# A change to a kernel

A Trainium2 kernel in raw Bass. Each change is traced through the code before it is run; then its result is given, and at the end why.

## The inputs

From the reference program:

~~~python
kernel_name = 'mk_prb_d1_jaxref_r8_e04012'
_drawn_inputs = setup_inputs
def setup_inputs(seed: int=0):
    np.random.seed(seed)
    _w = jnp.asarray
    def _L0_attn_setup():
        import jax, jax.numpy as jnp
        import numpy as np
        import math
        B, T, C = (4, 256, 128)
        N_HEAD = 16
        HEAD_DIM = C // N_HEAD
        key = jax.random.key(seed)
        k1, k2, k3, k4, k5 = jax.random.split(key, 5)
        s = 1.0 / math.sqrt(C)
        return {'x': jax.random.normal(k1, (B, T, C), dtype=jnp.float32), 'W_attn': jax.random.normal(k2, (3 * C, C), dtype=jnp.float32) * s, 'b_attn': jax.random.normal(k3, (3 * C,), dtype=jnp.float32) * 0.02, 'W_proj': jax.random.normal(k4, (C, C), dtype=jnp.float32) * s, 'b_proj': jax.random.normal(k5, (C,), dtype=jnp.float32) * 0.02}
    _L0_attn_in = _L0_attn_setup()
    def _L0_ffn_setup():
        import jax, jax.numpy as jnp
        import numpy as np
        N_EXPERT_CAPACITY = 2
        key = jax.random.key(seed)
        k1, k2, k3, k4 = jax.random.split(key, 4)
        B, S, D, E, F = (8, 128, 128, 8, 256)
        x = jax.random.normal(k1, (B, S, D), dtype=jnp.float32)
        choice_w = jax.random.uniform(k2, (E, D), dtype=jnp.float32, minval=-1.0, maxval=1.0) * (1.0 / np.sqrt(D))
        w1 = jax.random.uniform(k3, (E, D, F), dtype=jnp.float32, minval=-1.0, maxval=1.0) * (1.0 / np.sqrt(D))
        w2 = jax.random.uniform(k4, (E, F, D), dtype=jnp.float32, minval=-1.0, maxval=1.0) * (1.0 / np.sqrt(F))
        return {'x': x, 'choice_w': choice_w, 'w1': w1, 'w2': w2}
    _L0_ffn_in = _L0_ffn_setup()
    _d = {'L0_attn_x': _L0_attn_in['x'], 'L0_attn_W_attn': _L0_attn_in['W_attn'], 'L0_attn_b_attn': _L0_attn_in['b_attn'], 'L0_attn_W_proj': _L0_attn_in['W_proj'], 'L0_attn_b_proj': _L0_attn_in['b_proj'], 'L0_ffn_choice_w': _L0_ffn_in['choice_w'], 'L0_ffn_w1': _L0_ffn_in['w1'], 'L0_ffn_w2': _L0_ffn_in['w2']}
    _x0 = _d['L0_attn_x']
    _d['L0_attn_x'] = jax.random.normal(jax.random.fold_in(jax.random.key(seed), 1), (1, 2048, 128), dtype=_x0.dtype)
    del _x0
    return _d
def setup_inputs(seed=0):
    import zlib
    import numpy as np
    out = dict(_drawn_inputs(seed))
    spreads = {}
    factors = {'L0_attn_b_proj': 3.02}
    for name, (base, spread) in spreads.items():
        noise = np.random.default_rng([zlib.crc32(name.encode()), seed]).standard_normal(out[name].shape)
        drawn = base * np.exp(spread * noise) if base else spread * noise
        out[name] = jnp.asarray(drawn.astype(out[name].dtype))
    for name, factor in factors.items():
        out[name] = (out[name] * factor).astype(out[name].dtype)
    return out
~~~

## The kernel

This version passes the check below. Parts that the changes do not touch are left out, as marked.

~~~python
from contextlib import ExitStack
import concourse.bass as bass
from concourse import mybir
F32 = mybir.dt.float32
BF16 = mybir.dt.bfloat16
I32 = mybir.dt.int32
U32 = mybir.dt.uint32
F16 = mybir.dt.float16
ALU = mybir.AluOpType
ACT = mybir.ActivationFunctionType
AX = mybir.AxisListType
def block_kernel(nc, x, w_attn, b_attn, w_proj, b_proj, choice_w, w1, w2, out):
    T, C = x.shape[1], x.shape[2]
    P = 128
    NT = T // P
    H = 16
    D = C // H
    E, F = choice_w.shape[0], w1.shape[2]
    FH = F // P
    TOPK = T * 2 // E
    N = 512
    NC = T // N
    PIECES = [(0, N), (N, T)]
    TPC = N // P
    HG = 4
    G = H // HG
    SCALE = 1.0 / float(D) ** 0.5
    EPS = 1e-5
    BITS = 30
    INF = 3.0e38
    BOUND_LIMIT = 35.0 / SCALE / 1.02
    K_PART = [0, 0, 0, 1, 1, 2]
    Q_PART = [2, 0, 1, 0, 1, 0]
    ROWS = D * len(K_PART)
    NSH = 3
    KR = ROWS + NSH
    HALF = P // 2
    STEPS = []
    for _c in range(NC):
        _d = TPC * _c
        STEPS += [(_c, [(j, 0, N, 0)], []) for j in range(_d)]
        STEPS += [(_c, [(_d, 0, N, 0)], [0]),
                  (_c, [(_d + 1, P, N - P, 0), (_d + 3, N - P, P, N - P)], [0, N - P]),
                  (_c, [(_d + 2, 2 * P, 2 * P, 0)], [0])]
    NS = len(STEPS)
    HALF_STEP = [k for k in range(NS) if STEPS[k][1][0][2] == N // 2]
    CHUNK_END = [max(k for k in range(NS) if STEPS[k][0] == c) for c in range(NC)]
    CHUNK_START = [0] + [k + 1 for k in CHUNK_END[:-1]]
    FIRST_OF_KEYS = [CHUNK_END[c] - 2 for c in range(NC)]
    UNITS = [(k, p) for k in range(NS) for p in ([(0, 1)] if k in HALF_STEP else [(0,), (1,)])]
    NU = len(UNITS)
    FIRST_UNIT = [min(u for u in range(NU) if UNITS[u][0] == k) for k in range(NS)]
    LAST_UNIT = [max(u for u in range(NU) if UNITS[u][0] == k) for k in range(NS)]
    MASKS = [sum(len(UNITS[u:v]) for u, v in
                 [(FIRST_UNIT[i], LAST_UNIT[i] + 1) for i in range(k + 1) if STEPS[i][2]]) for k in range(NS)]
    SB = 3
    PB = 4
    LEAD = SB
    XB = 4
    SLOT_TILES = TOPK // P
    NO_SLOT = 4096.0
    RADIX = 2
    NV = (1 << RADIX) - 1
    ROUNDS = BITS // RADIX
    SEL_AT = ROUNDS + 1
    RANK_AT = SEL_AT + 1
    PACK_AT = RANK_AT + 1
    LIST_AT = PACK_AT + NT + 1
    def clear_of_half(at):
        k = at % NS
        return at + 1 if k in HALF_STEP else at - 1 if k + 1 in HALF_STEP else at
    EXPERT_AT, EXPERT_APART = LIST_AT + 5, 12
    TURNS = {}
    for _e in range(E):
        _x, _h0, _h1, _y0, _y1 = [clear_of_half(EXPERT_AT + EXPERT_APART * _e + d) for d in (0, 2, 4, 8, 10)]
        assert _h1 + 2 < _y0 < _y1 < G * NS and _h0 + 2 < _y0
        for _at, _turn in ((_x, ("x", 0)), (_h0, ("h", 0)), (_h1, ("h", 1)), (_y0, ("y", 0)), (_y1, ("y", 1))):
            assert _at not in [t for t in TURNS if TURNS[t][0][0] != "a"]
            TURNS.setdefault(_at, []).append((*_turn, _e))
        for _f, _at in enumerate((_h0 + 2, _h1 + 2)):
            TURNS.setdefault(_at, []).insert(0, ("a", _f, _e))
    def turns_of(kind, at):
        return [(i, e) for what, i, e in TURNS.get(at, []) if what == kind]
    INVERT_STEP = NS - 9
    DP = 4
    PRE = NT // 2
    SEL_0 = PRE + 1
    PK_P, PK_N, PK_GATE, PK_W = 0, 1, 2, 5
    PIECE_N = NT // 4
    LAST_OF_CHUNK = [LAST_UNIT[CHUNK_END[c]] for c in range(NC)]
    LAST_OF_KEYS = [max(LAST_UNIT[k] for k in range(NS) for b in STEPS[k][1] if b[0] // TPC == c)
                    for c in range(NC)]
    ctx = ExitStack()
    with ctx:
        def sb(name, shape, dt=F32):
            return ctx.enter_context(nc.sbuf_tensor(name, shape, dt))
        def sem(name):
            return ctx.enter_context(nc.semaphore(name))
        x_sb = sb("x_sb", [P, NT, C])
        xn = sb("xn", [P, NT, C])
        xnT = sb("xnT", [P, T])
        stats = sb("stats", [P, NT, 6])
        mv = sb("mv", [P, NT, 2])
        rstd = sb("rstd", [P, NT])
        ident = sb("ident", [P, P])
        w_rows = sb("w_rows", [P, 4, C])
        cw_rows = sb("cw_rows", [E, C])
        wT = sb("wT", [P, 4, C])
        cwT = sb("cwT", [P, E])
        b_qk = sb("b_qk", [P, 2])
        b_v = sb("b_v", [P, C])
# ... lines 112 to 150 left out
        ones_pp = sb("ones_pp", [P, P], BF16)
        w1_x = sb("w1_x", [P, XB, F])
        w2_x = sb("w2_x", [P, XB, FH, C])
        th = sb("th", [P, FH, TOPK])
        hT = sb("hT", [P, FH, TOPK])
        zero_rows = hT[0:H, :, :].rearrange("h f t -> h (f t)").bitcast(BF16)
        total = xn
        sel = sb("sel", [P, SEL_0 + NT + 1, 2, E], BF16)
# ... lines 159 to 165 left out
        high = sb("high", [P, NT, E])
        own_tile = sb("own_tile", [P, NT, E, SLOT_TILES], BF16)
        lane = sb("lane", [P, P], BF16)
        place = sb("place", [P, NT, 2], I32)
        onehot = sb("onehot", [P, 2, E, P], BF16)
        packed = sb("packed", [P, E, SLOT_TILES, PK_W])
        lane_int = part_int[:, 0, :, :].rearrange("p n e -> p (n e)")
        token = sb("token", [P, E, SLOT_TILES], U32)
        gate = sb("gate", [P, E, SLOT_TILES])
        past_parts = parts[:, :, :, :].rearrange("p s i t -> p (s i t)")
        payload = past_parts[:, 0:NT * E * PK_W].rearrange("p (n e w) -> p n e w", n=NT, e=E)
        placed = past_parts[:, NT * E * PK_W:NT * E * PK_W * (1 + SLOT_TILES)]\
            .rearrange("p (n e t w) -> p n e t w", n=NT, e=E, t=SLOT_TILES)
        X_AT = 2 * T
        assert NT * E * PK_W * (1 + SLOT_TILES) <= X_AT
        x_got = past_parts[:, X_AT:X_AT + 2 * XB * TOPK].bitcast(F32)\
            .rearrange("p (e s c) -> p e s c", e=XB, s=SLOT_TILES)
        xgT = sb("xgT", [P, TOPK])
        hx = m_space[:, 0:FH * TOPK].rearrange("p (f t) -> p f t", f=FH)
        y_exp = m_space[:, T // 2:T].rearrange("p (b t c) -> p b t c", b=2, t=SLOT_TILES)
        bank = [ctx.enter_context(nc.psum_tensor(f"bank{i}", [P, 2, N], F32)) for i in range(4)]
        scores = bank[:SB]
        acc = bank[3][:, 0]
        spare = bank[3][:, 1]
        product_dram = nc.dram_tensor("product_dram", [2, G, HG // 2, 2, ROWS, T], BF16, kind="Internal").ap()
        shift_dram = nc.dram_tensor("shift_dram", [G, HG // 2, 2, NSH, T], BF16, kind="Internal").ap()
        y_dram = nc.dram_tensor("y_dram", [G, HG, 32, T], F32, kind="Internal").ap()
        xn_dram = nc.dram_tensor("xn_dram", [T, C], F32, kind="Internal").ap()
        total_dram = nc.dram_tensor("total_dram", [T, C], F32, kind="Internal").ap()
# ... lines 195 to 234 left out
        SIDES = ("k", "q")
# ... lines 236 to 266 left out
        s_xgT_ps = sem("gathered_transposed")
        s_xgT = sem("gathered_T_ready")
        s_hread = sem("hidden_copied")
# ... lines 270 to 280 left out
        s_h = sem("hidden_product")
# ... lines 282 to 286 left out
        SPREAD_BANK = [4, 5, 7, 6]
        def flat(i):
            return bank[i // 2][:, i % 2, :]
        N_PIECE_DMAS = [2 * 3 + 2, 2 * 2 * 3 + 1]
        PRODUCTS = [slice(HALF * a, HALF * a + ROWS) for a in range(2)]
        SHIFTS = [slice(HALF * a + ROWS, HALF * a + KR) for a in range(2)]
        HEAD_ROWS = [slice(HALF * a, HALF * a + KR) for a in range(2)]
        N_CONST = 9
        block = ctx.enter_context(nc.Block())
        def stage_products(sp, g, cs, done):
            for a in reversed(range(2)):
                sp.dma_start(q_aug[PRODUCTS[a], :, cs],
                             product_dram[1, bass.ds(g, 1), :, a, :, cs].rearrange("g p r t -> r (g p) t"))\
                  .then_inc(done, 16)
        def stage_shifts(sp, g, cs, done):
            for a in reversed(range(2)):
                sp.dma_start(q_aug[SHIFTS[a], :, cs],
                             shift_dram[bass.ds(g, 1), :, a, :, cs].rearrange("g p i t -> i (g p) t"))\
                  .then_inc(done, 16)
        def stage_q(sp, g, cs, done):
            stage_products(sp, g, cs, done)
            stage_shifts(sp, g, cs, done)
        def stage_k(sp, g, cs, done):
            for a in reversed(range(2)):
                sp.dma_start(k_aug[PRODUCTS[a], :, cs],
                             product_dram[0, bass.ds(g, 1), :, a, :, cs].rearrange("g p r t -> r (g p) t"))\
                  .then_inc(done, 16)
        def chunk(c):
            return slice(c * N, (c + 1) * N)
        @block.sync
        def _(sp):
# ... lines 318 to 331 left out
            def store_part(i, side, part, done, cols):
                rows = [r for r, p in enumerate((K_PART, Q_PART)[side]) if p == part]
                step = rows[1] - rows[0] if len(rows) > 1 else 1
                a, b = cols or PIECES[i]
                sp.wait_ge(s_cast[side][i], part + 1)
                sp.dma_start(part_rows[side, :, rows[0]:rows[-1] + 1:step, a:b],
                             parts[:, side, part, a:b].unsqueeze(1).broadcast_to([P, len(rows), b - a]))\
                  .then_inc(done, 16)
            def store_parts(i, some, done, cols=None):
                for part in some:
                    for side in range(2):
                        store_part(i, side, part, done, cols)
# ... lines 344 to 346 left out
            def store_shifts(i, done):
                a, b = PIECES[i]
                sp.wait_ge(s_shift, i + 1)
                sp.dma_start(shift_rows[:, 0, a:b], shift[:, a:b]).then_inc(done, 16)
# ... lines 351 to 392 left out
                def send_y(c):
                    sp.wait_ge(s_accfree, NC * g + c + 2)
                    sp.dma_start(y_dram[bass.ds(g, 1), :, :, c * N:(c + 1) * N].rearrange("g h r t -> (g h r) t"),
                                 y_acc[:, c % 2, :]).then_inc(s_ysent[c % 2], 16)
                def load_y(c):
                    sp.wait_ge(s_ysent[c % 2], 16 * ((NC // 2) * g + c // 2 + 1) + 1)
                    cs = slice(c * N, (c + 1) * N)
                    sp.dma_start(y_den[:, c, :], y_flat[:, D, cs].rearrange("h (b t) -> h b t", b=DP))\
                      .then_inc(s_den[c], 16)
                    sp.dma_start(y_num[:, cs], y_flat[:, 0:D, cs]).then_inc(s_yload[c], 16)
# ... lines 403 to 418 left out
            for g in range(G):
                group(g, g == G - 1)
            sp.wait_ge(s_added, 16 * SLOT_TILES * E)
            total_t = total_dram.rearrange("(n p) c -> p n c", p=P)
            for c in range(NC):
# ... lines 424 to 431 left out
        def _(pool):
            steps = [0]
            def step(ins):
                steps[0] += 1
                ins.then_inc(s_pool, 1)
                pool.wait_ge(s_pool, steps[0])
# ... lines 438 to 479 left out
            pool.wait_ge(s_rp, 1)
            pool.tensor_scalar(half_gate[:, :, :], r_p[:, :, :], 0.5, None, ALU.mult).then_inc(s_route, 1)
            pool.wait_ge(s_route, 1)
            for w in range(2):
# ... lines 484 to 494 left out
            pool.wait_ge(s_route, 7)
            for i, (base, sign) in enumerate(((0, 1), (0, -1))):
                pool.affine_select(out=spread.rearrange("p b (h d) -> p b h d", d=D),
                                   in_=spread.rearrange("p b (h d) -> p b h d", d=D),
# ... lines 499 to 503 left out
            def fetch(e):
                i = e % XB
                pool.dma_start(w1_x[:, i, :], w1[e]).then_inc(s_got[i], 16)
                pool.dma_start(w2_x[:, i, :, :], w2[e].rearrange("(f p) c -> p f c", p=P)).then_inc(s_got[i], 16)
                for t in range(SLOT_TILES):
                    pool.indirect_dma_start(x_got[:, i, t, :], None, xn_dram,
                                            bass.IndirectOffsetOnAxis(ap=token[:, e, t:t + 1], axis=0))\
                        .then_inc(s_got[i], 16)
# ... lines 512 to 514 left out
            pool.wait_ge(s_token, 1)
            for e in range(XB):
                fetch(e)
            for e in range(E):
                pool.wait_ge(s_yexp, e + 2)
                if e >= 1:
                    pool.wait_ge(s_added, 16 * SLOT_TILES * e)
                    pool.sem_inc(s_yfree, 1)
                for t in range(SLOT_TILES):
                    pool.indirect_dma_start(total_dram, bass.IndirectOffsetOnAxis(ap=token[:, e, t:t + 1], axis=0),
                                            y_exp[:, e % 2, t, :], None, compute_op=ALU.add).then_inc(s_added, 16)
                if e + XB < E:
                    fetch(e + XB)
        @block.scalar
        def _(act):
            def deviation(c):
                ns = slice(TPC * c, TPC * (c + 1))
                act.wait_ge(s_var, c + 1)
                act.activation(rstd[:, ns], mv[:, ns, 1], ACT.Sqrt, bias=EPS).then_inc(s_std, 1)
            def copy_xnT(c):
                act.wait_ge(s_xt_ps, c + 1)
                act.activation(xnT[:, c * N:(c + 1) * N], flat(3 * (c % 2) + 2), ACT.Copy).then_inc(s_xt, 1)
            def cast(side, i, part):
                a, b = PIECES[i]
                src = (kT, qT)[side]
                if part >= 1:
                    act.wait_ge(s_rem[side][i], part)
                act.activation(parts[:, side, part, a:b], src[:, a:b], ACT.Copy).then_inc(s_cast[side][i], 1)
            def root(c):
                act.wait_ge(s_mm, c + 1)
                act.activation(bound[:, c * N:(c + 1) * N], bound_sq[:, c * N:(c + 1) * N], ACT.Sqrt)\
                   .then_inc(s_mb, 1)
            deviation(0)
# ... lines 548 to 551 left out
            for c in range(NC):
                if c + 1 < NC:
                    copy_xnT(c + 1)
                if c == 0:
                    act.wait_ge(s_bias, 48)
                act.wait_ge(s_qkv_ps, c + 1)
                cs = slice(c * N, (c + 1) * N)
                for side, (dst, ready) in enumerate(((kT, s_k), (qT, s_q))):
                    src = flat(3 * (c % 2) + 1 - side)
                    act.activation(sq[:, side, cs], src, ACT.Square, bias=b_qk[:, 1 - side:2 - side])\
                       .then_inc(s_sq, 1)
                    act.activation(dst[:, cs], src, ACT.Identity, bias=b_qk[:, 1 - side:2 - side]).then_inc(ready, 1)
                if c < 2:
                    if c == 0:
                        act.wait_ge(s_k, 1)
                        act.wait_ge(s_q, 1)
                    for side in range(2):
                        cast(side, 0, c)
                if c >= 2:
                    root(c - 2)
            act.wait_ge(s_k, NC)
            act.wait_ge(s_q, NC)
            cast(0, 1, 0)
            root(NC - 2)
            cast(1, 1, 0)
            root(NC - 1)
            act.wait_ge(s_ident, 1)
            act.activation(unread[:, :], ident[:, 0:1], ACT.Exp)
            for side in range(2):
                cast(side, 1, 1)
            act.sem_inc(s_exp, SB)
            act.sem_inc(s_pfree, PB)
            act.wait_ge(s_lmax, 1)
            act.activation(r_p[:, :, :], r_p[:, :, :], ACT.Exp).then_inc(s_lexp, 1)
            act.wait_ge(s_shift, 2)
            def expert_tanh(at):
                for f, e in turns_of("a", at):
                    act.wait_ge(s_hread, FH * e + f + 1)
                    act.activation(th[:, f, :], hx[:, f, :], ACT.Tanh, scale=0.5).then_inc(s_th, 1)
            def exponentials(g, u):
                k, pairs = UNITS[u]
                buf = scores[(NU * g + u) % SB]
                own = probs[:, (NS * g + k) % PB]
                act.wait_ge(s_sready, NU * g + u + 1)
                if u == FIRST_UNIT[k]:
                    act.wait_ge(s_pfree, NS * g + k + 1)
                if k in HALF_STEP:
                    src = buf[:, :, :].rearrange("q a (p n) -> q a p n", p=2)
                    dst = own[:, :, 0:N // 2].rearrange("q (p a) n -> q a p n", a=2)
                else:
                    src, dst = buf[:, :, :], own[:, 2 * pairs[0]:2 * pairs[0] + 2, :]
                act.activation(dst, src, ACT.Exp, scale=SCALE).then_inc(s_exp, 1)
            for g in range(G):
                for u in range(NU):
                    exponentials(g, u)
                    k = UNITS[u][0]
                    if u == FIRST_UNIT[k]:
                        expert_tanh(NS * g + k)
        @block.vector
        def _(dve):
            chain = [0]
            def link(ins):
                chain[0] += 1
                ins.then_inc(s_dve, 1)
                dve.wait_ge(s_dve, chain[0])
            def moments(c):
                dve.wait_ge(s_x[c], 16)
                for n in range(TPC * c, TPC * (c + 1)):
                    last = dve.bn_stats(stats[:, n, :], x_sb[:, n, :])
                link(last)
                for n in range(TPC * c, TPC * (c + 1)):
                    last = dve.bn_aggr(mv[:, n, :], stats[:, n, :])
                last.then_inc(s_var, 1)
            def layernorm(c):
                ns = slice(TPC * c, TPC * (c + 1))
                dve.wait_ge(s_std, c + 1)
                link(dve.reciprocal(rstd[:, ns], rstd[:, ns]))
                for n in range(TPC * c, TPC * (c + 1)):
                    last = dve.tensor_scalar(xn[:, n, :], x_sb[:, n, :], mv[:, n, 0:1], rstd[:, n:n + 1],
                                             ALU.subtract, ALU.mult)
                last.then_inc(s_xn, 1)
            def value_rows(c):
                if c == 0:
                    dve.wait_ge(s_bias, 48)
                dve.wait_ge(s_qkv_ps, c + 1)
                dve.tensor_tensor(v_all[:, TPC * c:TPC * (c + 1), :],
                                  flat(3 * (c % 2) + 2).rearrange("p (n c) -> p n c", n=TPC),
                                  b_v[:, :].unsqueeze(1).broadcast_to([P, TPC, C]), ALU.add).then_inc(s_v, 1)
            def key_maxima(c):
                if c == 0:
                    dve.wait_ge(s_const, 3)
                dve.wait_ge(s_norm[0], c + 1)
                ns = slice(PRE + TPC * c, PRE + TPC * (c + 1))
                first = dve.reduce_max(kk_tile[:, 0, ns], flat(7)[0:H, :].rearrange("h (n p) -> h n p", n=TPC), AX.X)
                first.then_inc(s_kmax, 1)
                dve.wait_ge(s_kmax, c + 1)
                for i in range(2):
                    w = i + 1
                    link(dve.tensor_tensor(kk_tile[:, i + 1, ns], kk_tile[:, i, ns],
                                           kk_tile[:, i, PRE + TPC * c - w:PRE + TPC * (c + 1) - w], ALU.max))
                if c > 0:
                    link(dve.tensor_tensor(kk_tile[:, 2, ns], kk_tile[:, 2, ns],
                                           kk_max[:, TPC * c - 1:TPC * c].broadcast_to([H, TPC]), ALU.max))
            def square_bound(c):
                dve.wait_ge(s_norm[1], c + 1)
                tiles = "h (n p) -> h n p"
                cs = chunk(c)
                dve.tensor_tensor(bound_sq[:, cs].rearrange(tiles, n=TPC), flat(6)[0:H, :].rearrange(tiles, n=TPC),
                                  kk_max[:, TPC * c:TPC * (c + 1)].unsqueeze(2).broadcast_to([H, TPC, P]),
                                  ALU.mult).then_inc(s_mm, 1)
                dve.wait_ge(s_mm, c + 1)
                dve.reduce_max(chunk_max[:, c:c + 1], bound_sq[:, cs], AX.X).then_inc(s_cmax, 1)
            def shifts(i, last):
                a, b = PIECES[i]
                dve.wait_ge(s_mb, last)
                dve.tensor_scalar(shift[:, a:b], bound[:, a:b], -1.02, None, ALU.mult).then_inc(s_shift, 1)
            def remainder(side, i, part):
                a, b = PIECES[i]
                src = (kT, qT)[side]
                dve.wait_ge(s_cast[side][i], part + 1)
                dst, done = ((src, s_rem), (parts[:, side, 2, :], s_cast))[part]
                dve.tensor_tensor(dst[:, a:b], src[:, a:b], parts[:, side, part, a:b], ALU.subtract)\
                   .then_inc(done[side][i], 1)
# ... lines 675 to 697 left out
            dve.wait_ge(s_fall, 1)
            dve.tensor_scalar(flag[:, :], flag_max[:, 1:2], BOUND_LIMIT ** 2, None, ALU.is_gt).then_inc(s_flag, 1)
            remainder(1, 1, 0)
            remainder(0, 1, 1)
# ... lines 702 to 716 left out
            with dve.If(loose > 0):
                dve.sem_inc(s_gread, 1)
                dve.sem_inc(s_gsent, 1)
                with dve.Fori(0, G) as g:
                    for h in range(HG):
                        for n in range(NT):
                            i = h * NT + n
                            dve.wait_ge(s_gscore, HG * NT * g + i + 1)
                            own = flat(n // TPC)[:, (n % TPC) * P:(n % TPC + 1) * P]
                            dve.tensor_tensor(own, own, future[:, :], ALU.add).then_inc(s_gstep, 1)
                            dve.wait_ge(s_gstep, 2 * (HG * NT * g + i) + 1)
                            width = (n + 1) * P
# ... lines 729 to 736 left out
                    dve.wait_ge(s_gsent, 16 * NSH * HG * g + 1)
                    dve.tensor_scalar(row_max[:, :], row_max[:, :], -1.0, None, ALU.mult).then_inc(s_gpart, 1)
                    for i in range(NSH):
                        dve.wait_ge(s_gpart, (2 * NSH - 1) * g + 2 * i + 1)
# ... lines 741 to 753 left out
            def slot_step(ins):
                steps[0] += 1
                ins.then_inc(s_slot, 1)
                dve.wait_ge(s_slot, steps[0])
            sel_own = sel[:, SEL_0:SEL_0 + NT, :, :]
            searched = [0]
            def search_step(ins):
                searched[0] += 1
                ins.then_inc(s_search, 1)
                dve.wait_ge(s_search, searched[0])
            def search(k):
                if k == 0:
                    search_step(dve.memset(cand[:, 0, 0, :], 0.0))
                if k in range(1, ROUNDS + 1):
                    old, new = cand[:, (k - 1) % 2], cand[:, k % 2]
                    dve.wait_ge(s_count, k)
                    counts = spare[:, 0:NV * NT * E].rearrange("p (v n e) -> p v e n", v=NV, e=E)
                    search_step(dve.reduce_sum(passed[:, :, :], counts, AX.X))
                    search_step(dve.scalar_tensor_tensor(out=old[:, 1:, :], in0=passed[:, :, :],
                                                         scalar=TOPK - 0.5, in1=old[:, 1:, :],
                                                         op0=ALU.is_ge, op1=ALU.mult))
                    dst = new[:, 0, :] if k < ROUNDS else thr[:, :]
                    search_step(dve.reduce_max(dst, old.rearrange("p v e -> p e v"), AX.X))
                if k in range(ROUNDS):
                    own = cand[:, k % 2]
                    for v in range(1, NV + 1):
                        last = dve.tensor_scalar(own[:, v, :].bitcast(I32), own[:, 0, :].bitcast(I32),
                                                 v << (BITS - RADIX * (k + 1)), None, ALU.bitwise_or)
                    search_step(last)
                    dve.tensor_tensor(above[:, :, :, :],
                                      r_p[:, :, :].unsqueeze(1).broadcast_to([P, NV, NT, E]),
                                      own[:, 1:, :].unsqueeze(2).broadcast_to([P, NV, NT, E]), ALU.is_ge)\
                       .then_inc(s_above, 1)
                if k == SEL_AT:
# ... lines 788 to 800 left out
            def route(k):
                if k == RANK_AT:
                    dve.wait_ge(s_rank, 1)
                    ranks = spare[:, 0:(NT + 1) * 2 * E].rearrange("p (n s e) -> p n s e", s=2, e=E)
                    slot_step(dve.tensor_copy(sel_count[:, :], ranks[:, NT, 0, :]))
                    slot_step(dve.tensor_tensor(slot_eq[:, :, :], ranks[:, 0:NT, 1, :],
# ... lines 807 to 813 left out
                    slot_step(dve.tensor_copy(slot_int[:, :, :], slot[:, :, :]))
                    dve.tensor_scalar(part_int[:, 0, :, :], slot_int[:, :, :], P - 1, None, ALU.bitwise_and)
                    slot_step(dve.tensor_scalar(part_int[:, 1, :, :], slot_int[:, :, :], 7, None,
                                                ALU.logical_shift_right))
                    dve.tensor_copy(low[:, :, :], part_int[:, 0, :, :])
                    slot_step(dve.tensor_copy(high[:, :, :], part_int[:, 1, :, :]))
                    for t in range(SLOT_TILES):
                        last = dve.tensor_scalar(own_tile[:, :, :, t], high[:, :, :], float(t), None, ALU.is_equal)
                    slot_step(last)
                n = k - PACK_AT
                if n in range(NT):
                    if n >= 2:
                        dve.wait_ge(s_pack, n - 1)
                    if n == 0:
                        dve.wait_ge(s_payload, 1)
                    if n % PIECE_N == 0:
                        ns = slice(n, n + PIECE_N)
                        shape = [P, PIECE_N * E, SLOT_TILES, PK_W]
                        dve.tensor_tensor(
                            placed[:, ns].rearrange("p n e t w -> p (n e) t w"),
                            payload[:, ns].rearrange("p n e w -> p (n e) w").unsqueeze(2).broadcast_to(shape),
                            own_tile[:, ns].rearrange("p n e t -> p (n e) t").unsqueeze(3).broadcast_to(shape),
                            ALU.mult)
                    dve.tensor_tensor(onehot[:, n % 2, :, :], lane[:, :].unsqueeze(1).broadcast_to([P, E, P]),
                                      low[:, n, :].unsqueeze(2).broadcast_to([P, E, P]), ALU.is_equal)\
                       .then_inc(s_onehot, 1)
                if k == LIST_AT:
                    dve.wait_ge(s_pack, NT)
                    slot_step(dve.tensor_copy(packed[:, :, :, :], spare[:, 0:E * SLOT_TILES * PK_W].rearrange(
                        "p (e t w) -> p e t w", e=E, t=SLOT_TILES)))
                    dve.scalar_tensor_tensor(out=token[:, :, :], in0=packed[:, :, :, PK_N], scalar=float(P),
                                             in1=packed[:, :, :, PK_P], op0=ALU.mult, op1=ALU.add)
                    slot_step(dve.tensor_tensor(gate[:, :, :], packed[:, :, :, PK_GATE + 2],
                                                packed[:, :, :, PK_GATE + 1], ALU.add))
                    dve.tensor_tensor(gate[:, :, :], gate[:, :, :], packed[:, :, :, PK_GATE], ALU.add)\
                       .then_inc(s_token, 1)
            def expert(at):
                for _, e in turns_of("x", at):
                    dve.wait_ge(s_xgT_ps, e + 1)
                    dve.tensor_copy(xgT[:, :], spare).then_inc(s_xgT, 1)
                for f, e in turns_of("h", at):
                    dve.wait_ge(s_h, FH * e + f + 1)
                    dve.tensor_copy(hx[:, f, :], spare).then_inc(s_hread, 1)
                for f, e in turns_of("a", at):
                    dve.wait_ge(s_th, FH * e + f + 1)
                    dve.scalar_tensor_tensor(out=hT[:, f, :], in0=th[:, f, :], scalar=1.0, in1=hx[:, f, :],
                                             op0=ALU.add, op1=ALU.mult).then_inc(s_ha, 1)
                for half, e in turns_of("y", at):
                    if half == 1:
                        dve.wait_ge(s_mo, e + 1)
                        dve.wait_ge(s_yfree, e + 1)
                        own = gate[:, e, :]
                        dve.tensor_tensor(y_exp[:, e % 2, :, :], spare.rearrange("p (t c) -> p t c", t=SLOT_TILES),
                                          own.unsqueeze(2).broadcast_to([P, SLOT_TILES, C]), ALU.mult)\
                           .then_inc(s_yexp, 1)
            def mask(g, k):
                places = STEPS[k][2]
                if not places:
                    return
                own = probs[:, (NS * g + k) % PB].rearrange("q h (b n) -> q h b n", n=P)
                own = own[:, :, 0:TPC:TPC - 1, :] if len(places) == 2 else own[:, :, 0:1, :]
                for u in range(FIRST_UNIT[k], LAST_UNIT[k] + 1):
                    pairs = UNITS[u][1]
                    tile = own[:, 2 * pairs[0]:2 * pairs[-1] + 2]
                    dve.wait_ge(s_exp, NU * g + SB + u + 1)
                    dve.tensor_tensor(tile, tile, causal[:, :].unsqueeze(1).unsqueeze(1).broadcast_to(
                        [P, 2 * len(pairs), len(places), P]), ALU.min).then_inc(s_mask, 1)
            def invert(c):
                dve.wait_ge(s_den[c], 16)
                dve.reciprocal(y_den[:, c, :], y_den[:, c, :]).then_inc(s_rec, 1)
            def group(g):
                src = v_all[:, :, HG * D * g:HG * D * (g + 1)].rearrange("p n (h d) -> p n h d", h=HG)
                dve.tensor_copy(v_grp[:, :, :, 0:D], src).then_inc(s_vgrp, 1)
                mask(g, 0)
                for k in range(NS):
                    c = STEPS[k][0]
                    if k in CHUNK_END:
                        dve.wait_ge(s_pfree, PB + NS * g + k + 1)
                        dve.wait_ge(s_ysent[c % 2], 16 * ((NC // 2) * g + c // 2) + 1)
                        dve.tensor_copy(y_acc[:, c % 2, :], acc).then_inc(s_accfree, 1)
                    search(NS * g + k)
                    route(NS * g + k)
                    if k + 1 < NS:
                        mask(g, k + 1)
                    expert(NS * g + k)
                    if k == INVERT_STEP and g == G - 1:
                        for i in range(NC - 1):
                            invert(i)
            for g in range(G):
                group(g)
            def normalise(c):
                dve.wait_ge(s_recps, c + 1)
                dve.wait_ge(s_yload[c], 16)
                cs = slice(c * N, (c + 1) * N)
                dve.tensor_tensor(y_num[:, cs], y_num[:, cs], flat(SPREAD_BANK[c]), ALU.mult).then_inc(s_y, 1)
            for c in range(NC - 1):
# ... lines 910 to 918 left out
        def _(pe):
# ... lines 920 to 924 left out
            def transpose_xn(c):
                pe.wait_ge(s_xn, c + 1)
                if c >= 2:
                    pe.wait_ge(s_v, c - 1)
                for t in range(TPC):
                    last = pe.transpose(flat(3 * (c % 2) + 2)[:, t * P:(t + 1) * P], xn[:, TPC * c + t, :], ident[:, :])
                last.then_inc(s_xt_ps, 1)
            def qkv(c):
# ... lines 933 to 938 left out
                for i in range(2):
                    pe.matmul(flat(f + i), wT[:, i, :], xnT[:, c * N:(c + 1) * N], start=True, stop=True)
                for t in range(TPC):
                    last = pe.matmul(flat(f + 2)[:, t * C:(t + 1) * C], xnT[:, c * N + t * P:c * N + (t + 1) * P],
                                     wT[:, 2, :], start=True, stop=True)
                last.then_inc(s_qkv_ps, 1)
            def norms(c):
                if c == 0:
                    pe.wait_ge(s_const, 2)
                else:
                    pe.wait_ge(s_kmax, c)
                pe.wait_ge(s_sq, 2 * c + 1)
                pe.matmul(flat(7)[0:H, :], head_sel[:, :], sq[:, 0, chunk(c)], start=True, stop=True)\
                  .then_inc(s_norm[0], 1)
                pe.wait_ge(s_sq, 2 * c + 2)
                if c >= 1:
                    pe.wait_ge(s_mm, c)
                pe.matmul(flat(6)[0:H, :], head_sel[:, :], sq[:, 1, chunk(c)], start=True, stop=True)\
                  .then_inc(s_norm[1], 1)
            transpose_xn(0)
# ... lines 959 to 969 left out
            for n in range(NT):
                last = pe.matmul(flat(6)[:, n * E:(n + 1) * E], xnT[:, n * P:(n + 1) * P], cwT[:, :],
                                 start=True, stop=True)
            last.then_inc(s_logit, 1)
            pe.wait_ge(s_k, NC)
# ... lines 975 to 979 left out
            with pe.If(loose > 0):
                with pe.Fori(0, G) as g:
                    pe.wait_ge(s_gstage, 16 * 4 * (g + 1))
                    for h in range(HG):
                        for n in range(NT):
                            pe.wait_ge(s_gread, HG * NT * g + h * NT + n + 1)
                            for c in range(n // TPC + 1):
                                last = pe.matmul(flat(c), q_aug[PRODUCTS[h % 2], h // 2, n * P:(n + 1) * P],
                                                 k_aug[PRODUCTS[h % 2], h // 2, c * N:(c + 1) * N],
                                                 start=True, stop=True)
                            last.then_inc(s_gscore, 1)
            def score(g, u):
                k, pairs = UNITS[u]
                c, blocks, _ = STEPS[k]
                if u == FIRST_UNIT[k] and k in CHUNK_START:
                    pe.wait_ge(s_stage_q[c], 16 * 4 * (g + 1))
                if u == FIRST_UNIT[k] and k in FIRST_OF_KEYS:
                    pe.wait_ge(s_stage_k[c], 16 * 2 * (g + 1))
                pe.wait_ge(s_exp, NU * g + u + 1)
                for i, p in enumerate(pairs):
                    for j, first, width, at in blocks:
                        at += i * (N // 2)
                        for a in range(2):
                            last = pe.matmul(scores[(NU * g + u) % SB][:, a, at:at + width],
                                             k_aug[HEAD_ROWS[a], p, j * P:(j + 1) * P],
                                             q_aug[HEAD_ROWS[a], p, c * N + first:c * N + first + width],
                                             start=True, stop=True)
                last.then_inc(s_sready, 1)
            def values(g, k):
# ... lines 1009 to 1013 left out
                if places:
                    pe.wait_ge(s_mask, MASKS[-1] * g + MASKS[k])
                else:
                    pe.wait_ge(s_exp, NU * g + SB + LAST_UNIT[k] + 1)
                for j, first, width, at in blocks:
                    for h in range(HG):
                        last = pe.matmul(acc[32 * h:32 * h + 32, first:first + width], v_grp[:, j, h, :],
                                         probs[:, (NS * g + k) % PB, h, at:at + width],
                                         start=(k in CHUNK_START), stop=(k in CHUNK_END))
                last.then_inc(s_pfree, 1)
            def search(k):
                if k in range(1, ROUNDS + 1):
                    pe.wait_ge(s_above, k)
                    pe.matmul(spare[:, 0:NV * NT * E], ones_pp[:, :], above[:, :, :, :].rearrange("p v n e -> p (v n e)"),
                              start=True, stop=True).then_inc(s_count, 1)
            def route(k):
                if k == RANK_AT:
                    pe.wait_ge(s_sel, 1)
                    own = sel[:, SEL_0:, :, :].rearrange("p n s e -> p (n s e)")
                    earlier = sel_sum[:, 1, PRE:, :, :].rearrange("p n s e -> p (n s e)")
                    pe.matmul(spare[:, 0:(NT + 1) * 2 * E], tri[:, :], own, start=True, stop=False)
                    pe.matmul(spare[:, 0:(NT + 1) * 2 * E], ones_pp[:, :], earlier, start=False, stop=True)\
                      .then_inc(s_rank, 1)
                n = k - PACK_AT - 1
                if n in range(NT):
                    pe.wait_ge(s_onehot, n + 1)
                    w = SLOT_TILES * PK_W
                    for e in range(E):
                        last = pe.matmul(spare[:, w * e:w * (e + 1)], onehot[:, n % 2, e, :],
                                         placed[:, n, e, :, :].rearrange("p t w -> p (t w)"),
                                         start=(n == 0 and e == 0), stop=(n == NT - 1 and e == E - 1),
                                         skip_group_check=True)
                    last.then_inc(s_pack, 1)
            def expert(at):
                for _, e in turns_of("x", at):
                    if e == 0:
                        pe.wait_ge(s_token, 1)
                    pe.wait_ge(s_yexp, e + 1)
                    pe.wait_ge(s_got[e % XB], 16 * (SLOT_TILES + 2) * (e // XB + 1))
                    for t in range(SLOT_TILES):
                        last = pe.transpose(spare[:, t * P:(t + 1) * P], x_got[:, e % XB, t, :], ident[:, :])
                    last.then_inc(s_xgT_ps, 1)
                for f, e in turns_of("h", at):
                    if f == 0:
                        pe.wait_ge(s_xgT, e + 1)
                    else:
                        pe.wait_ge(s_hread, FH * e + f)
                    pe.matmul(spare, w1_x[:, e % XB, f * P:(f + 1) * P], xgT[:, :], start=True, stop=True)\
                      .then_inc(s_h, 1)
                for half, e in turns_of("y", at):
                    if half == 0:
                        pe.wait_ge(s_ha, FH * (e + 1))
                    for t in range(SLOT_TILES // 2 * half, SLOT_TILES // 2 * (half + 1)):
                        for f in range(FH):
                            last = pe.matmul(spare[:, t * C:(t + 1) * C], hT[:, f, t * P:(t + 1) * P],
                                             w2_x[:, e % XB, f, :], start=(f == 0), stop=(f == FH - 1))
                    if half == 1:
                        last.then_inc(s_mo, 1)
            def scores_ahead(g, k):
                for u in range(FIRST_UNIT[k] + LEAD, LAST_UNIT[k] + LEAD + 1):
                    if u < NU:
                        score(g, u)
                    elif g + 1 < G:
                        score(g + 1, u - NU)
            def group(g):
                for k in range(NS):
                    scores_ahead(g, k)
                    search(NS * g + k)
                    route(NS * g + k)
                    expert(NS * g + k)
                    values(g, k)
            for u in range(LEAD):
                score(0, u)
            for g in range(G):
                group(g)
            def spread_inverses(c):
                pe.wait_ge(s_rec, c + 1)
                if SPREAD_BANK[c] == 7:
                    pe.wait_ge(s_yexp, E + 1)
                w = N // DP
                for b in range(DP):
                    last = pe.matmul(flat(SPREAD_BANK[c])[:, b * w:(b + 1) * w], spread[:, b, :], y_den[:, c, :],
                                     start=True, stop=True)
                last.then_inc(s_recps, 1)
            def project(c):
                pe.wait_ge(s_y, c + 1)
                for t in range(TPC):
                    n = TPC * c + t
                    last = pe.matmul(flat(c)[:, t * C:(t + 1) * C], y_num[:, n * P:(n + 1) * P], wT[:, 3, :],
                                     start=True, stop=True)
                last.then_inc(s_att, 1)
            pe.wait_ge(s_spread, 1)
# ... lines 1106 to 1111 left out
_INS = ['L0_attn_x', 'L0_attn_W_attn', 'L0_attn_b_attn', 'L0_attn_W_proj', 'L0_attn_b_proj', 'L0_ffn_choice_w',
        'L0_ffn_w1', 'L0_ffn_w2']
def kernel(**inputs):
# ... lines 1115 to 1120 left out
    for name in _INS:
        a = _np.ascontiguousarray(inputs[name])
        arrays[f"in_{name}_dram"] = a
        args.append(nc.dram_tensor(f"in_{name}_dram", a.shape, _mybir.dt.from_np(a.dtype), kind="ExternalInput").ap())
    shape = inputs['L0_attn_x'].shape
    args.append(nc.dram_tensor("out_0_dram", shape, _mybir.dt.float32, kind="ExternalOutput").ap())
    block_kernel(nc, *args)
    r = _run(nc, [arrays], core_ids=[0])
    return r.results[0]["out_0_dram"]
~~~

## The check

Each version is built for the chip and then run in the instruction-level simulator with its race detector on. The run must end, and the outputs must be finite and agree with the reference within bounds. A version can fail by a data race, a semaphore race, a deadlock, NaN or inf, wrong values, a read of memory that it has not written, or a refusal by the build. The simulator fills memory that was never written with NaN and refuses most reads of bytes that still belong to an earlier tile.

## Change 1, to the kernel above

~~~diff
--- before.py
+++ after.py
@@ -66,19 +66,17 @@
     RANK_AT = SEL_AT + 1
     PACK_AT = RANK_AT + 1
     LIST_AT = PACK_AT + NT + 1
-    def clear_of_half(at):
-        k = at % NS
-        return at + 1 if k in HALF_STEP else at - 1 if k + 1 in HALF_STEP else at
-    EXPERT_AT, EXPERT_APART = LIST_AT + 5, 12
+    EXPERT_AT, EXPERT_APART = LIST_AT + 4, 12
     TURNS = {}
     for _e in range(E):
-        _x, _h0, _h1, _y0, _y1 = [clear_of_half(EXPERT_AT + EXPERT_APART * _e + d) for d in (0, 2, 4, 8, 10)]
-        assert _h1 + 2 < _y0 < _y1 < G * NS and _h0 + 2 < _y0
-        for _at, _turn in ((_x, ("x", 0)), (_h0, ("h", 0)), (_h1, ("h", 1)), (_y0, ("y", 0)), (_y1, ("y", 1))):
-            assert _at not in [t for t in TURNS if TURNS[t][0][0] != "a"]
-            TURNS.setdefault(_at, []).append((*_turn, _e))
-        for _f, _at in enumerate((_h0 + 2, _h1 + 2)):
-            TURNS.setdefault(_at, []).insert(0, ("a", _f, _e))
+        _base = EXPERT_AT + EXPERT_APART * _e
+        for _d, _turn in enumerate([("x", 0), ("x", 1), ("h", 0), ("h", 1), ("h", 2), ("h", 3), None, None,
+                                    ("y", 0), ("y", 1), ("y", 2), ("y", 3)]):
+            if _turn:
+                TURNS.setdefault(_base + _d, []).append((*_turn, _e))
+        for _f in range(FH):
+            TURNS.setdefault(_base + 2 * _f + 5, []).append(("a", _f, _e))
+    assert max(TURNS) < G * NS
     def turns_of(kind, at):
         return [(i, e) for what, i, e in TURNS.get(at, []) if what == kind]
     INVERT_STEP = NS - 9
@@ -586,7 +584,7 @@
             act.wait_ge(s_shift, 2)
             def expert_tanh(at):
                 for f, e in turns_of("a", at):
-                    act.wait_ge(s_hread, FH * e + f + 1)
+                    act.wait_ge(s_hread, 2 * (FH * e + f + 1))
                     act.activation(th[:, f, :], hx[:, f, :], ACT.Tanh, scale=0.5).then_inc(s_th, 1)
             def exponentials(g, u):
                 k, pairs = UNITS[u]
@@ -848,18 +846,20 @@
                     dve.tensor_tensor(gate[:, :, :], gate[:, :, :], packed[:, :, :, PK_GATE], ALU.add)\
                        .then_inc(s_token, 1)
             def expert(at):
-                for _, e in turns_of("x", at):
-                    dve.wait_ge(s_xgT_ps, e + 1)
-                    dve.tensor_copy(xgT[:, :], spare).then_inc(s_xgT, 1)
-                for f, e in turns_of("h", at):
-                    dve.wait_ge(s_h, FH * e + f + 1)
-                    dve.tensor_copy(hx[:, f, :], spare).then_inc(s_hread, 1)
+                for half, e in turns_of("x", at):
+                    own = slice(half * TOPK // 2, (half + 1) * TOPK // 2)
+                    dve.wait_ge(s_xgT_ps, 2 * e + half + 1)
+                    dve.tensor_copy(xgT[:, own], spare[:, own]).then_inc(s_xgT, 1)
+                for i, e in turns_of("h", at):
+                    own = slice(i % 2 * TOPK // 2, (i % 2 + 1) * TOPK // 2)
+                    dve.wait_ge(s_h, 2 * FH * e + i + 1)
+                    dve.tensor_copy(hx[:, i // 2, own], spare[:, own]).then_inc(s_hread, 1)
                 for f, e in turns_of("a", at):
                     dve.wait_ge(s_th, FH * e + f + 1)
                     dve.scalar_tensor_tensor(out=hT[:, f, :], in0=th[:, f, :], scalar=1.0, in1=hx[:, f, :],
                                              op0=ALU.add, op1=ALU.mult).then_inc(s_ha, 1)
-                for half, e in turns_of("y", at):
-                    if half == 1:
+                for t, e in turns_of("y", at):
+                    if t == SLOT_TILES - 1:
                         dve.wait_ge(s_mo, e + 1)
                         dve.wait_ge(s_yfree, e + 1)
                         own = gate[:, e, :]
@@ -1045,29 +1045,30 @@
                                          skip_group_check=True)
                     last.then_inc(s_pack, 1)
             def expert(at):
-                for _, e in turns_of("x", at):
+                for half, e in turns_of("x", at):
                     if e == 0:
                         pe.wait_ge(s_token, 1)
                     pe.wait_ge(s_yexp, e + 1)
                     pe.wait_ge(s_got[e % XB], 16 * (SLOT_TILES + 2) * (e // XB + 1))
-                    for t in range(SLOT_TILES):
+                    for t in range(SLOT_TILES // 2 * half, SLOT_TILES // 2 * (half + 1)):
                         last = pe.transpose(spare[:, t * P:(t + 1) * P], x_got[:, e % XB, t, :], ident[:, :])
                     last.then_inc(s_xgT_ps, 1)
-                for f, e in turns_of("h", at):
+                for i, e in turns_of("h", at):
+                    f, half = i // 2, i % 2
+                    own = slice(half * TOPK // 2, (half + 1) * TOPK // 2)
                     if f == 0:
-                        pe.wait_ge(s_xgT, e + 1)
+                        pe.wait_ge(s_xgT, 2 * e + half + 1)
                     else:
-                        pe.wait_ge(s_hread, FH * e + f)
-                    pe.matmul(spare, w1_x[:, e % XB, f * P:(f + 1) * P], xgT[:, :], start=True, stop=True)\
+                        pe.wait_ge(s_hread, 2 * FH * e + i - 1)
+                    pe.matmul(spare[:, own], w1_x[:, e % XB, f * P:(f + 1) * P], xgT[:, own], start=True, stop=True)\
                       .then_inc(s_h, 1)
-                for half, e in turns_of("y", at):
-                    if half == 0:
+                for t, e in turns_of("y", at):
+                    if t == 0:
                         pe.wait_ge(s_ha, FH * (e + 1))
-                    for t in range(SLOT_TILES // 2 * half, SLOT_TILES // 2 * (half + 1)):
-                        for f in range(FH):
-                            last = pe.matmul(spare[:, t * C:(t + 1) * C], hT[:, f, t * P:(t + 1) * P],
-                                             w2_x[:, e % XB, f, :], start=(f == 0), stop=(f == FH - 1))
-                    if half == 1:
+                    for f in range(FH):
+                        last = pe.matmul(spare[:, t * C:(t + 1) * C], hT[:, f, t * P:(t + 1) * P],
+                                         w2_x[:, e % XB, f, :], start=(f == 0), stop=(f == FH - 1))
+                    if t == SLOT_TILES - 1:
                         last.then_inc(s_mo, 1)
             def scores_ahead(g, k):
                 for u in range(FIRST_UNIT[k] + LEAD, LAST_UNIT[k] + LEAD + 1):
~~~

### Trace

1. The hunks in order.
- Hunk 1 drops `clear_of_half`, moves `EXPERT_AT` to `LIST_AT + 4`, and rebuilds `TURNS`: x halves at base+0 and +1, h quarters at +2 to +5, "a" at +5 and +7, y tiles at +8 to +11.
- Hunk 2 changes ScalarE's `s_hread` wait to `2 * (FH * e + f + 1)`.
- Hunk 3 splits VectorE's x and h copies out of `spare` into column halves (`xgT`, `hx`, `s_xgT_ps`, `s_xgT`, `s_h`, `s_hread`) and moves the `y_exp` write to `t == SLOT_TILES - 1`.
- Hunk 4 splits TensorE's transposes and h matmuls into halves of `spare`, with one y tile per turn and new counts on `s_xgT` and `s_hread`.

2. Numbers. T=2048, E=8, F=256: NT=16, FH=2, TOPK=512, SLOT_TILES=4, NC=4, G=4. Chunk c has 4c+3 steps: 3+7+11+15 gives NS=36 and G*NS=144. ROUNDS=15, SEL_AT=16, RANK_AT=17, PACK_AT=18, LIST_AT=35, EXPERT_AT=39. Bases run 39, 51, ..., 123, the last turn is 134, so `assert max(TURNS) < G * NS` holds. Twelve turns at spacing 12 never overlap between experts. `spare = bank[3][:, 1]` is [128, 512] fp32, 2 KiB per partition. The Trainium skill, "PSUM — Partial Sum Buffer", gives 2 KiB as one bank, so `spare[:, 0:256]` and `spare[:, 256:512]` share it. The halved operands are contiguous fp32 slices, PSUM to SBUF on VectorE and 256-column matmul outputs, both legal.

3. Do the counts meet? For expert e, TensorE increments `s_xgT_ps` once per half, and VectorE waits 2e+1 and 2e+2: 1, 2 for e=0; 7, 8 for e=3; 15, 16 for e=7. `s_h` gains 4 per expert, and VectorE waits 4e+i+1, ending at 32. ScalarE waits `s_hread` for 4e+2 (f=0, copies i=0,1 fill `hx[:, 0, :]`) and 4e+4 (f=1). At base+5 the VectorE order is h then a, so copy i=3 precedes the `s_th` wait, and tanh f=0 needs only the copy from base+3. Every wait equals a count its single incrementing engine reaches. Step 39 is k=3 of group 1, after `s_token` at step 35; the last turns of `search` and `route` on `spare` end there, and the e==0 wait on `s_token` covers them.

4. Who writes the bytes read? Half 0 transposes t=0,1 into columns 0:256, half 1 transposes t=2,3 into 256:512, and each copy reads its own half after its `s_xgT_ps` count. Matmul i=0 reads `xgT[:, 0:256]` after `s_xgT >= 2e+1`, i=1 reads `xgT[:, 256:512]` after 2e+2. Each h matmul has `start=True, stop=True`, so clearing the bank's written-bits loses no open sum. For y, each t runs f=0 (start) then f=1 consecutively; a later start clears bits and leaves data. Contents are complete on every read.

5. Same-address reuse of `spare`. h0 writes 0:256 after the x0 copy (`s_xgT >= 2e+1`). h1 writes 256:512 after the x1 copy. h2 waits `s_hread >= 4e+1`, the h0 copy, same columns. h3 waits 4e+2, the h1 copy. y at t=0 waits `s_ha >= 2(e+1)`, raised at base+7 by an instruction behind the h3 copy on VectorE, as before the change. The next x0 waits `s_yexp >= e+1`, unchanged. By address each write follows its reader.

6. By bank the question differs: does a TensorE write to one half run while VectorE reads the other? The same skill page states that two engines on one bank and quadrant collide even at disjoint columns, and that the guard must be by bank. All these accesses span 128 partitions. Four pairs per expert have no direct wait:
- x1 transposes at base+1 against the x0 copy at base: x1 waits only `s_token`, `s_yexp`, `s_got`, all already met at x0.
- h0 at base+2 against the x1 copy at base+1: it waits 2e+1, the x0 copy only.
- h1 at base+3 against the h0 copy, h2 against the h1 copy (waits 4e+1), h3 against the h2 copy (waits 4e+2).
The old code waited for the whole-bank copy each time: `s_xgT >= e+1`, `s_hread >= FH*e+f`.

7. Does an indirect chain close them? Between TensorE's expert turns at step a and a+1 lie `values(g, k)` and `scores_ahead(g, k+1)`. `values` waits `s_mask` for step k, but VectorE issues `mask(g, k)` during step a-1, before its `expert(a-1)`, far ahead of the copy at step a. Otherwise it waits `s_exp` from ScalarE. `score` waits `s_exp`, and at the start of a chunk or of its keys also `s_stage_q` or `s_stage_k`; in its loop ScalarE waits directly for VectorE only through `s_hread` in `expert_tanh` at base+5 and base+7, and its `s_pfree` wait leads back to `values`. Lines 1009 to 1013 of `values` are left out and are not relied on.

8. First trip by hand, e=0. Step 39 (k=3, no mask places): TensorE transposes x0 and raises `s_xgT_ps` to 1. It runs `values(1, 3)` on `s_exp`, then `scores_ahead(1, 4)`, then step 40: x1 transposes into `spare[:, 256:512]`. VectorE at step 39 runs `dve.tensor_copy(xgT[:, own], spare[:, own])` on 0:256 once `s_xgT_ps >= 1`. No printed TensorE wait between x0 and x1 names a semaphore raised by that copy or any later VectorE instruction; ScalarE's first `s_hread` wait comes at step 44. The read of the bank and the write to it are unordered. Step 41 repeats this with h0 against the x1 copy. A middle expert (base 75, k=3) and the last (base 123, k=15; steps 123, 124) have the same shape, with no mask in those steps.

9. Remaining places. The tanh write to `th[:, f, :]` follows the previous expert's `hT` read through `s_hread`, raised by later VectorE copies. The `hx` copy for the next expert follows VectorE's `s_th` wait. `hT` rewritten at the next base+5 follows the `s_mo` wait at base+11. `xgT` rewritten at the next x0 follows `s_xgT_ps`, raised by a transpose issued after h3 and gated by `s_yexp`. The removed `clear_of_half` carried no waits: for a half step such as k=9 (step 45, empty here) or k=20 (step 56, "a" turn of e=1), `u == FIRST_UNIT[k]` still fires `expert_tanh` once. At step 56 tanh needs the copy from step 54, which needs matmul h1 of step 54, issued without dependence on later exponentials. No cycle forms.

10. Weighing. Counts, contents and deadlock close in steps 3, 4, 5 and 9. The fault is the bank sharing of steps 6 to 8: TensorE writes one half of `spare` with nothing ordering it against VectorE's read of the other half of the same bank. The missing order exists on every schedule, first at steps 39 and 40. Because the columns are disjoint, the values would agree if only addresses counted, which leaves some chance of a pass. The forecast is a PSUM bank conflict reported as a data race.

Verdict before the run: it fails with a data race (chance of passing: 30 in 100).

### Result

The version failed with a data race.

~~~text
PsumBankConflict: PSUM bank conflict (core 0): DVE READ(bank3) and the earlier PE WRITE(bank3) both use PSUM bank 7, partitions 0-31, and nothing orders them: the earlier instruction is PE instruction #588 and engine DVE is only synchronized with PE instructions through #578.
Prior Instruction I-4511 :  PE Matmult out=[dt.float32@bank3_set+896:[[1024, 128], [1, 128]]] in=[dt.float32@ident_set:[[128, 128], [1, 128]], dt.float32@parts_set+2432:[[6144, 128], [1, 128]]] start_tensor_calc=True stop_tensor_calc=True is_transpose=True tile_size=(128, 128) tile_position=(0, 0)  update:S[gathered_transposed]++1
Current Instruction I-2998 : DVE TensorCopy wait:S[gathered_transposed]>=1 out=[dt.float32@xgT_set:[[512, 128], [1, 256]]] in=[dt.float32@bank3_set+512:[[1024, 128], [1, 256]]]  update:S[gathered_T_ready]++1
~~~

## Trying a fix

Step 8 found this pair: PE #588, the x1 transpose `t=3` (offset 896), against the x0 copy I-2998 (offset 512), both in PSUM bank 7; DVE knows PE only through #578. Each later half write must wait for the preceding copy, at all of step 6's pairs.

~~~diff
--- before.py
+++ after.py
@@ -1051,4 +1051,5 @@
                     pe.wait_ge(s_yexp, e + 1)
                     pe.wait_ge(s_got[e % XB], 16 * (SLOT_TILES + 2) * (e // XB + 1))
+                    pe.wait_ge(s_xgT, 2 * e + half)
                     for t in range(SLOT_TILES // 2 * half, SLOT_TILES // 2 * (half + 1)):
                         last = pe.transpose(spare[:, t * P:(t + 1) * P], x_got[:, e % XB, t, :], ident[:, :])
@@ -1057,8 +1058,8 @@
                     f, half = i // 2, i % 2
                     own = slice(half * TOPK // 2, (half + 1) * TOPK // 2)
-                    if f == 0:
-                        pe.wait_ge(s_xgT, 2 * e + half + 1)
+                    if i == 0:
+                        pe.wait_ge(s_xgT, 2 * e + 2)
                     else:
-                        pe.wait_ge(s_hread, 2 * FH * e + i - 1)
+                        pe.wait_ge(s_hread, 2 * FH * e + i)
                     pe.matmul(spare[:, own], w1_x[:, e % XB, f * P:(f + 1) * P], xgT[:, own], start=True, stop=True)\
                       .then_inc(s_h, 1)
~~~

x1 now waits for the x0 copy, h0 for both x copies, and each later h quarter for the copy before it, so bank 7 never has a write beside a read. The new risk is a cycle: VectorE's copy at step a follows `mask(g, k + 1)`, whose scores TensorE issued by step a through `LEAD` = 3, so none is seen. The left-out lines and a fault hidden behind the first leave a small doubt. Chance of passing: 91 in 100.

The patched version passed the check.

The patched version passed, so the run confirms that the added order is enough and closes no cycle; it was not run on a chip. The patch cures the fault and keeps the halves. It gives up only the overlap of a TensorE write with the preceding copy out of the bank. At half 0 the new `s_xgT` wait asks for `2 * e`, a count already met, and adds no order. The h waits were not run alone.

## Why change 1 failed

The rule comes from the Trainium skill, "PSUM — Partial Sum Buffer": two engines on one bank and quadrant collide even at disjoint columns, so the guard goes by bank and quadrant, and every access here covers all four quadrants. Before the change each x or h turn filled `spare` whole and one copy emptied it, so the wait for that copy covered the bank as well as the data. On a chip the harm comes when the two accesses overlap in time: the page reports status 1004 and wrong data for colliding reads.

The trace in hindsight. Step 6 decided it and step 8 named the reported pair. One count is false: step 6 says "Four pairs per expert have no direct wait", while its own list holds five (x1, h0, h1, h2, h3). Step 7's place for the mask holds only for `k` of 1 or more: `mask(g, 0)` comes at the head of its group, after the `expert` of the step before, but still ahead of any copy of its own step, so the conclusion stands. The four h pairs break the same rule at other places, which the trace named; the patched version closes them too, and no run shows them alone. Steps 7 and 8 could not read the left-out opening of `values`; the message shows no order there for the first pair. The doubt of step 10, whether disjoint columns count, is settled: the check goes by bank and partitions, not by columns.

To carry over. When a change splits one PSUM bank into column halves that TensorE writes and VectorE reads in alternate turns, check that each access is ordered, directly or through a chain of waits, against the other engine's accesses to the same bank and quadrant, not only against those to its own columns.
